# A change to a kernel

A Trainium2 kernel in raw Bass. Each change is traced through the code before it is run; then its result is given, and at the end why.

## The inputs

From the reference program:

~~~python
kernel_name = 'mk_vit_tower_postln_d1_tok_img256_r4_00bbb9'
~~~

The reference program's inputs, by name, type and shape:

~~~text
x: float32 [64, 64, 64, 1]
L0_tok_p_w: float32 [32, 3]
L0_tok_p_b: float32 [32]
L0_tok_fw: float32 [4, 2, 32, 32, 12, 12, 2]
L0_tok_w1_w: float32 [4, 32, 32]
L0_tok_w1_b: float32 [4, 32]
L0_tok_w2_w: float32 [4, 32, 32]
L0_tok_w2_b: float32 [4, 32]
L0_tok_q1_w: float32 [4, 32]
L0_tok_q1_b: float32 [4]
L0_tok_q2_w: float32 [1, 4]
L0_tok_q2_b: float32 [1]
L0_attn_Wq_comp: float32 [64, 64]
L0_attn_Wkv_comp: float32 [64, 64]
L0_attn_Wqc: float32 [64, 48]
L0_attn_Wqr: float32 [64, 16]
L0_attn_Wkc: float32 [64, 48]
L0_attn_Wkr: float32 [64, 16]
L0_attn_Wv: float32 [64, 64]
L0_ffn_router_w1: float32 [64, 32]
L0_ffn_router_b1: float32 [32]
L0_ffn_router_w2: float32 [32, 6]
L0_ffn_router_b2: float32 [6]
L0_ffn_expert_w1: float32 [6, 64, 64]
L0_ffn_expert_b1: float32 [6, 64]
L0_ffn_expert_w2: float32 [6, 64, 64]
L0_ffn_expert_b2: float32 [6, 64]
L0_ffn_expert_w3: float32 [6, 64, 64]
L0_ffn_expert_b3: float32 [6, 64]
~~~

## The kernel

This version passes the check below. Parts that the changes do not touch are left out, as marked.

~~~python
from contextlib import ExitStack
import numpy as np
import concourse.bass as bass
from concourse import mybir
F32 = mybir.dt.float32
F32R = mybir.dt.float32r
ALU = mybir.AluOpType
ACT = mybir.ActivationFunctionType
AX = mybir.AxisListType
B, S, C, L, NQ = 64, 64, 32, 4, 4
NKX, NKY = 24, 12
BP = B // 2
OG = C // 4
K6 = NKY // 2
PM = K6 * 2 * NKX
D, E, HID, RH = 64, 6, 64, 32
HR = 16
NEG = -3.0e38
LAYOUT = [("ident", 128), ("row_inv", 128), ("col_inv", 128), ("col_fwd", 64), ("row_fwd", 224),
          ("gx_part", 4), ("gy_row", 32), ("same", 16), ("rep", 128), ("pick_out", 128),
          ("gmodes", PM), ("quarter", 4), ("of_pair", BP),
          ("cos_q", 64), ("sin_q", 64), ("cos_k", 64), ("sin_k", 64), ("causal", 64), ("rank", 6), ("own", 16)]
AT = {}
for _name, _width in LAYOUT:
    AT[_name] = (sum(w for n, w in LAYOUT[:len(AT)]), _width)
NCONST = sum(w for _, w in LAYOUT)
def constants():
# ... lines 28 to 73 left out
    fields = np.stack([np.tile(grid[:, None], (1, S)), np.tile(grid[None], (S, 1)), np.ones((S, S))])
# ... lines 75 to 95 left out
    for n, m in (("cos", cos), ("sin", sin)):
        f[n + "_k"][:] = np.tile(m, (2, 1))
        f[n + "_q"][:] = np.tile(m, (2, 1)) / np.sqrt(D)
    f["causal"][:] = np.where(np.arange(64)[None] > (p % 64)[:, None], NEG, 0)
    f["rank"][:] = np.arange(E, 0, -1)
    f["own"][:] = p[:, None] // E == np.arange(16)
    return np.concatenate([f[n] for n, _ in LAYOUT], 1).astype(np.float32)
SMALL = [("px", 32), ("q1T", 4), ("w2n", L * 32), ("comps", 8), ("q1b", 1), ("q2", 1), ("q2b", 1),
         ("b1", L), ("w2b", L), ("WqcT", 64), ("WkvcT", 64), ("Wq", 64), ("Wqs", 64),
         ("Wk", 64), ("Wks", 64), ("Wv", 64), ("rw1", 32), ("rw2", 6), ("rb1", 1), ("rb2", 6),
         ("eb1", 3), ("eb2", 3), ("eb3", D)]
SAT = {}
for _name, _width in SMALL:
    SAT[_name] = (sum(w for n, w in SMALL[:len(SAT)]), _width)
NSMALL = sum(w for _, w in SMALL)
def program(nc, x, fw, w12, pT, small, ew, const, out):
    with ExitStack() as ctx:
        def sb(name, *shape, dtype=F32):
            return ctx.enter_context(nc.sbuf_tensor(name, [128, *shape], dtype))
        def sem(name):
            return ctx.enter_context(nc.semaphore(name))
        ps = ctx.enter_context(nc.psum_tensor("ps", [128, 8, 512], F32))
        cs = sb("cs", NCONST)
        sm = sb("sm", NSMALL)
        def K(name):
            a, w = AT[name]
            return cs[:, a:a + w]
        def W(name):
            a, w = SAT[name]
            return sm[:, a:a + w]
        H = sb("H", BP, K6, 2, NKX)
        Z = sb("Z", K6, NKX, BP, 2)
        G = sb("G", BP, 2, 4, 32)
        fws = sb("fws", K6 * NKX, 2, C)
        w1c = sb("w1c", 128)
        w2c = sb("w2c", 128)
        pbd = sb("pbd", 128)
        dc = sb("dc", K6, 2, NKX)
        qs_all = sb("qs_all", L, 2, 8, NQ)
        qs = sb("qs", 2, 8, NQ)
        Z1 = sb("Z1", K6, 2, 2, NKX)
        Zt = sb("Zt", OG, 2, 32, 2)
        V = sb("V", 2, OG, 128, dtype=F32R)
        ci = sb("ci", 2, 128, dtype=F32R)
        R = sb("R", 2, 32, 2, OG, 2)
        RT = sb("RT", 2, 2, 4, 2, 64)
        US = sb("US", OG, 128)
        U = sb("U", 2 * NKY, C)
        XS = sb("XS", NKY, 2, C)
        XT = sb("XT", PM)
        q1w2 = U[0:32, 0, 0:L * NQ]
        comp = sb("comp", 12)
        gxp = sb("gxp", 4)
        S0 = sb("S0", 4, 32)
        XN = R[:].rearrange("p a b c d e -> p (a b c d e)")
        XNT = RT[:].rearrange("p a b c d e -> p (a b c d e)")
        HC = Z1[:].rearrange("p a b c d -> p (a b c d)")[:, 0:PM]
        pb = Z1[:].rearrange("p a b c d -> p (a b c d)")[:, PM:PM + 128]
        PSEL = Z[:].rearrange("p a b c d -> p (a b c d)")[:, 0:BP * 128]
        load_s = sem("load_s")
        load_fw = sem("load_fw")
        load_w12 = sem("load_w12")
        load_p = sem("load_p")
        load_x = sem("load_x")
        load_xg = sem("load_xg")
        wr_zero = sem("wr_zero")
        w_neg = sem("w_neg")
        w1_neg = sem("w1_neg")
# ... lines 164 to 168 left out
        hc_ps = sem("hc_ps"); psel_ready = sem("psel_ready"); h0_ps = sem("h0_ps"); h0_sb = sem("h0_sb")
        g_init = sem("g_init")
        mix_pe = sem("mix_pe")
        z_act = sem("z_act"); z_dve = sem("z_dve")
        dc_ready = sem("dc_ready")
        h_whole = sem("h_whole")
        pe_w1 = sem("pe_w1"); pe_t = sem("pe_t"); pe_a = sem("pe_a"); pe_b = sem("pe_b")
        pe_c = sem("pe_c"); pe_tu = sem("pe_tu"); pe_d = sem("pe_d")
        pe_t2 = sem("pe_t2"); pe_w2 = sem("pe_w2"); pe_g = sem("pe_g")
        z1_re = sem("z1_re"); z1_im = sem("z1_im"); zt_0 = sem("zt_0"); zt_1 = sem("zt_1")
        v_first = sem("v_first"); v_rest = sem("v_rest")
        ci_first = sem("ci_first"); ci_rest = sem("ci_rest")
        r_ready = sem("r_ready"); us_ready = sem("us_ready"); rt_ready = sem("rt_ready"); u_ready = sem("u_ready")
        x_re = sem("x_re"); x_im = sem("x_im"); xt_ready = sem("xt_ready"); h_add = sem("h_add"); g_add = sem("g_add")
        stored = sem("stored")
        waited = sem("waited")
        tail_load = sem("tail_load")
        def r_part(h, q):
            return R[:].rearrange("p i g h o x -> p h o (i g) x")[:, h, 4 * q:4 * q + 4]
        def zt_copy(copy, half):
            src = ps[0:96, 4 + half, 0:384].rearrange("p (a g o) -> p g a o", g=2 * OG, o=2)
            return copy(Zt[0:96].rearrange("p g h a o -> p (g h) a o")[:, :, 12 * half:12 * half + 12, :], src)
        HB = (slice(0, 48), slice(64, 112))
        def xs_copy(copy, ri):
            return copy(XS[0:48, :, ri, :], ps[64 * ri:64 * ri + 48, 6, 0:384].rearrange("p (a c) -> p a c", c=C))
        block = ctx.enter_context(nc.Block())
        xg = x.rearrange("b (h t l z) (u y) o -> u z h l t b (y o)", h=2, t=8, l=2, u=2)
        Zf = Z[:].rearrange("p a b c d -> p (a b c d)")
        Hf = H[:].rearrange("p a b c d -> p (a b c d)")
        Ff = fws[:].rearrange("p a b c -> p (a b c)")
        NT = 16 * 128
        TOK, XTT, QT, KT = [Zf[:, NT * i:NT * i + NT] for i in range(4)]
        VT, PR, PT, Y1 = [Hf[:, NT * i:NT * i + NT] for i in range(4)]
        N1, N1T, T0, T1 = [Ff[:, NT * i:NT * i + NT] for i in range(4)]
        RHS = QT
        H1 = [KT[:, 512 * i:512 * i + 512] for i in range(3)]
        H2 = [VT[:, 512 * i:512 * i + 512] for i in range(3)]
        GP = PR[:, 0:1536]
        OUT = T0
# ... lines 208 to 224 left out
        T = {n: sem("t_" + n) for n in names}
        @block.sync
        def _(sp):
            sp.dma_start(XN.rearrange("p (b y) -> p b y", y=S), x.rearrange("(b i) x y o -> (i x) b (y o)", i=2)).then_inc(load_x, 16)
            sp.dma_start(cs[:], const).then_inc(load_s, 16)
            sp.dma_start(sm[:], small).then_inc(load_s, 16)
            sp.wait_ge(wr_zero, 1)
            for b in range(4):
                sp.dma_start(pbd[3 * b:3 * b + 3, 32 * b:32 * b + 32], pT).then_inc(load_p, 16)
            def layer_w12(l):
                for kyp in range(2):
                    for ri in range(2):
                        r = 64 * kyp + 32 * ri
                        sp.dma_start(w1c[r:r + 32, r:r + 32], w12[bass.ds(l, 1), 0, :, :].rearrange("a i o -> (a i) o")).then_inc(load_w12, 16)
                        sp.dma_start(w2c[r:r + 32, r:r + 32], w12[bass.ds(l, 1), 1, :, :].rearrange("a i o -> (a i) o")).then_inc(load_w12, 16)
            sp.dma_start(fws[:].rearrange("p a b c -> p (a b c)"), fw[0]).then_inc(load_fw, 16)
            layer_w12(0)
            with sp.Fori(0, L - 1) as l:
                sp.wait_ge(mix_pe, (l + 1) * 18)
                sp.dma_start(fws[:].rearrange("p a b c -> p (a b c)"), fw[bass.ds(l + 1, 1)].rearrange("a p n -> (a p) n")).then_inc(load_fw, 16)
                sp.wait_ge(pe_w2, (l + 1) * BP)
                layer_w12(l + 1)
            sp.wait_ge(mix_pe, L * 18)
            XG = fws[:].rearrange("p a b c -> p (a b c)")[:, 0:BP * 256].rearrange("p (b h l y) -> p h l b y", h=2, l=2, y=32)
            for q in range(NQ):
                for u in range(2):
                    for z in range(2):
                        for xh in range(2):
                            for xl in range(2):
                                r = 8 * u + 4 * z + q
                                sp.dma_start(XG[r:r + 113:16, xh, xl], xg[u, z, xh, xl]).then_inc(load_xg, 16)
            sp.wait_ge(T["zero"], 1)
            for e in range(E):
                r, q = slice(64 * (e % 2), 64 * (e % 2) + 64), 128 * (e // 2) + 64 * (e % 2)
                sp.dma_start(ew2[r, q:q + 64], ew[r, 384 + 64 * (e // 2):448 + 64 * (e // 2)]).then_inc(T["t_load"], 16)
                sp.dma_start(ew3[r, q:q + 64], ew[r, 576 + 64 * (e // 2):640 + 64 * (e // 2)]).then_inc(T["t_load"], 16)
            sp.wait_ge(pe_g, L * BP)
            sp.dma_start(ew1, ew[:, 0:384]).then_inc(T["t_load"], 16)
            od = out.rearrange("(h p i) x d -> p i x h d", p=2, i=2)
            ov = OUT.rearrange("p (h i d) -> p i h d", i=2, d=D)
            for n in range(8):
                i, j = n // 4, n % 4
                sp.wait_ge(T["y_sb"], n + 1)
                for p in range(2):
                    sp.dma_start(od[p, i][:, 4 * j:4 * j + 4], ov[64 * p:64 * p + 64, i, 4 * j:4 * j + 4]).then_inc(stored, 16)
            sp.wait_ge(stored, 16 * 16)
        @block.tensor
        def _(pe):
            mm = pe.matmul
            def own_wait():
                pe.sem_inc(waited, 1)
            pe.wait_ge(load_s, 32)
            for l in range(L):
                a = mm(ps[0:32, 0, 4 * l:4 * l + 4], W("w2n")[0:32, 32 * l:32 * l + 32], W("q1T")[0:32, :], start=True, stop=True)
            a.then_inc(setup_pe, 1)
            pe.wait_ge(setup_dve, 1)
            mm(ps[:, 1, 0:16], K("rep")[0:32, :], q1w2, start=True, stop=True)
            mm(ps[:, 2, 0:8], XT[0:32, 0:128], W("comps")[0:32, :], start=True, stop=True).then_inc(setup_pe, 1)
            for w, name in enumerate(("Wq", "Wqs", "Wk", "Wks", "Wv")):
                for i in range(2):
                    a = mm(ps[64 * i:64 * i + 64, 3, 64 * w:64 * w + 64], W("WqcT" if w < 2 else "WkvcT")[0:64, :], W(name)[0:64, :], start=True, stop=True)
            a.then_inc(T["w_ps"], 1)
            pe.wait_ge(load_x, 16)
            pe.wait_ge(setup_dve, 2)
            for j in range(4):
                for k in range(4):
                    c = 512 * j + 128 * k
                    a = pe.transpose(ps[:, j, 128 * k:128 * k + 128], XN[:, c:c + 128], K("ident"))
                a.then_inc(e_pe, 1)
            for j in range(4):
                pe.wait_ge((e_act, e_dve)[j % 2], j // 2 + 1)
                a = mm(ps[64 * (j % 2):64 * (j % 2) + 64, 4 + j // 2, :], K("col_fwd"), XNT[:, 512 * j:512 * j + 512], start=True, stop=True)
                if j % 2:
                    a.then_inc(e_pe, 1)
            for j in range(2):
                pe.wait_ge((e_act, e_dve)[j], 3)
                for k in range(4):
                    a = pe.transpose(ps[:, 6 + j, 128 * k:128 * k + 128], US[:, 4 * j + k, :], K("ident"))
                a.then_inc(e_pe, 1)
            pe.wait_ge(load_p, 64)
            mm(ps[:, 4, 0:PM], pbd[0:12, :], K("gmodes")[0:12, :], start=True, stop=True).then_inc(hc_ps, 1)
            pe.wait_ge(e_dve, 4)
            for j in range(2):
                a = mm(ps[0:112, 6, 0:384], K("row_fwd")[:, 112 * j:112 * j + 112],
                       U[:, NKY * j:NKY * j + NKY, :].rearrange("p a b -> p (a b)"), start=(j == 0), stop=(j == 1))
            a.then_inc(e_pe, 1)
            pe.wait_ge(e_dve, 5)
            pe.wait_ge(e_act, 4)
            xs = XS[0:48].rearrange("p (k a) b c -> p k (a b c)", a=2)
            for k in range(K6):
                a = pe.transpose(ps[:, 7, 48 * k:48 * k + 48], xs[:, k], K("ident")[0:48, 0:48])
            a.then_inc(e_pe, 1)
            pe.wait_ge(e_act, 5)
            pe.wait_ge(psel_ready, 1)
            for t in range(BP):
                if t >= 4:
                    pe.wait_ge(h0_sb, t - 3)
                mm(ps[:, t % 4, 0:PM], PSEL[:, 128 * t:128 * t + 128], XT[:, :], start=True, stop=True).then_inc(h0_ps, 1)
            def front(n, t):
                src = Z[:, :, :, bass.ds(t, 1), :]
                mm(ps[:, 4, 0:PM], w1c[:, :], src.rearrange("p k x a b -> p k (a b) x"), start=True, stop=True).then_inc(pe_w1, 1)
            def front_t(n):
                pe.wait_ge(z1_im, 4 * n + 4)
                for k in range(K6):
                    a = pe.transpose(ps[0:96, 4 + k // 3, 128 * (k % 3):128 * (k % 3) + 128],
                                     Z1[:, k].rearrange("p a b c -> p (a b c)"), K("ident"))
                a.then_inc(pe_t, 1)
            def front_a(n):
                pe.wait_ge(zt_0, n + 1)
                pe.wait_ge(zt_1, n + 1)
                for og in range(OG):
                    a = mm(ps[0:112, 4 + og // 4, 128 * (og % 4):128 * (og % 4) + 128],
                           Zt[0:96, og].rearrange("p h a b -> p (h a b)")[:, 0:112], K("row_inv")[0:96, :], start=True, stop=True)
                    if og % 4 == 3:
                        a.then_inc(pe_a, 1)
            def back1(n, q):
                for h in range(2):
                    pe.wait_ge(v_rest, 4 * n + 2 * q + h + 1)
                    if q == 1 and h == 1:
                        pe.wait_ge(g_add, n + 1)
                    for part in range(2):
                        a = mm(ps[:, 2 * q + h, :], ci[0:112, part, :],
                               V[0:112, h, 4 * q:4 * q + 4, :].rearrange("p a b -> p (a b)"), start=(part == 0), stop=(part == 1))
                    a.then_inc(pe_b, 1)
            def back2(n):
                pe.wait_ge(h_add, n + 1)
                for q in range(2):
                    pe.wait_ge(r_ready, 4 * n + 2 * q + 2)
                    own_wait()
                    for h in range(2):
                        a = mm(ps[64 * h:64 * h + 64, 6 + q, :], K("col_fwd"),
                               r_part(h, q), start=True, stop=True)
                    a.then_inc(pe_c, 1)
            def back3(n):
                for q in range(2):
                    pe.wait_ge(us_ready, 2 * n + q + 1)
                    for og in range(4):
                        a = pe.transpose(ps[:, 6 + q, 128 * og:128 * og + 128], US[:, 4 * q + og, :], K("ident"))
                    a.then_inc(pe_tu, 1)
            def back4(n):
                pe.wait_ge(u_ready, n + 1)
                for j in range(2):
                    a = mm(ps[0:112, 6, 0:384], K("row_fwd")[:, 112 * j:112 * j + 112],
                           U[:, NKY * j:NKY * j + NKY, :].rearrange("p a b -> p (a b)"), start=(j == 0), stop=(j == 1))
                a.then_inc(pe_d, 1)
            def grow(n):
                pe.wait_ge(rt_ready, 2 * n + 2)
                for v in range(2):
                    for xt in range(4):
                        a = mm(ps[32 * xt:32 * xt + 32, 3, 0:256], qs[:, v].rearrange("p a b -> p (a b)"),
                               RT[:, :, :, xt, v, :], start=(v == 0), stop=(v == 1))
                a.then_inc(pe_g, 1)
            def back5(n):
                pe.wait_ge(x_re, n + 1)
                pe.wait_ge(x_im, n + 1)
                own_wait()
                xs = XS[0:48].rearrange("p (k a) b c -> p k (a b c)", a=2)
                for k in range(K6):
                    a = pe.transpose(ps[:, 7, 48 * k:48 * k + 48], xs[:, k], K("ident")[0:48, 0:48])
                a.then_inc(pe_t2, 1)
            def back6(n):
                pe.wait_ge(xt_ready, n + 1)
                mm(ps[:, 6, 0:PM], w2c[:, :], XT[:, :], start=True, stop=True).then_inc(pe_w2, 1)
            with pe.Fori(0, L) as l:
                pe.wait_ge(h_whole, l + 1)
                pe.wait_ge(load_fw, l * 16 + 16)
                pe.wait_ge(w_neg, l * 2 + 2)
                for m in range(18):
# ... lines 393 to 395 left out
                    for s in range(8):
                        k, kxi = divmod(8 * m + s, NKX)
                        for kyp in range(2):
                            r = slice(64 * kyp, 64 * kyp + 64)
                            a = mm(ps[r, m % 4, 64 * s:64 * s + 64], fws[r, 8 * m + s].rearrange("p a b -> p (a b)"),
                                   H[r, :, k, :, kxi], start=True, stop=True)
                    a.then_inc(mix_pe, 1)
                pe.wait_ge(z_act, l * 9 + 9)
                pe.wait_ge(z_dve, l * 9 + 9)
                pe.wait_ge(q_cur, l + 1)
                pe.wait_ge(ci_rest, 1)
                pe.wait_ge(load_w12, l * 128 + 128)
                pe.wait_ge(w1_neg, l * 2 + 2)
# ... lines 409 to 436 left out
            for j in range(4):
# ... lines 438 to 449 left out
                a.then_inc(T["h_ps"], 1)
            def turn(j, bank0, src, ready, done):
                pe.wait_ge(ready, j + 1)
                for k in range(4):
                    c = 512 * j + 128 * k
                    a = pe.transpose(ps[:, bank0 + j, 128 * k:128 * k + 128], src[:, c:c + 128], K("ident"))
                a.then_inc(done, 1)
# ... lines 457 to 459 left out
            for j in range(4):
                if j >= 2:
                    pe.wait_ge(T["qk_mul"], 4 * j - 4)
                for w in range(4):
                    mm(ps[:, 4 * (j % 2) + w, :], wb[:, w, :], XTT[:, 512 * j:512 * j + 512], start=True, stop=True).then_inc(T["qk_ps"], 1)
            for j in range(4):
                pe.wait_ge(T["qk_mul"], 9 + j)
# ... lines 467 to 480 left out
            def values(j):
                pe.wait_ge(T["pt_sb"], j + 1)
                for k in range(4):
                    for i in range(2):
                        c = 512 * j + 128 * k + 64 * i
                        for p in range(2):
                            r = slice(64 * p, 64 * p + 64)
                            a = mm(ps[r, 4 + j, 128 * k + 64 * i:128 * k + 64 * i + 64], PT[r, c:c + 64], VT[r, c:c + 64], start=True, stop=True)
                a.then_inc(T["o_ps"], 1)
# ... lines 490 to 495 left out
            for j in range(4):
                if j < 3:
                    turn(j + 1, 0, N1, T["n1_sb"], T["nt_ps"])
                pe.wait_ge(T["nt_sb"], j + 1)
                mm(ps[0:64, 4 + j, :], wr1[:, :], N1T[:, 512 * j:512 * j + 512], start=True, stop=True).then_inc(T["rh_ps"], 1)
            pe.wait_ge(T["rh_sb"], 4)
            for g in range(16):
                a = mm(ps[:, 7, 12 * g:12 * g + 12], RHS[0:64, 128 * g:128 * g + 128], wr2[0:64].rearrange("p a b -> p (a b)"), start=True, stop=True)
            a.then_inc(T["lg_ps"], 1)
            pe.wait_ge(T["t_load"], 16 * 13)
            for n in range(8):
                i, j = n // 4, n % 4
                r = slice(64 * i, 64 * i + 64)
                for p in range(3):
                    m = 3 * n + p
                    if m >= 2:
                        pe.wait_ge(T["l1_sb"], m - 1)
                    mm(ps[:, m % 2, :], ew1[r, 128 * p:128 * p + 128], N1T[r, 512 * j:512 * j + 512], start=True, stop=True).then_inc(T["l1_ps"], 1)
                for p in range(3):
                    m = 3 * n + p
                    pe.wait_ge(T["l1_sb"], m + 1)
                    if m >= 2:
                        pe.wait_ge(T["l2_sb"], m - 1)
                    mm(ps[:, 2 + m % 2, :], ew2[:, 128 * p:128 * p + 128], H1[p], start=True, stop=True).then_inc(T["l2_ps"], 1)
                if n == 1:
                    pe.wait_ge(T["gate"], 1)
                    for k in range(2):
                        a = pe.transpose(ps[0:96, 7, 128 * k:128 * k + 128], gt[:, 0].rearrange("p a b -> p (a b)")[:, 96 * k:96 * k + 96], K("ident"))
                    a.then_inc(T["gt_ps"], 1)
                    pe.wait_ge(T["gt_sb"], 1)
                    pe.wait_ge(T["eb3_rdy"], 1)
                    for k in range(4):
                        if k:
                            pe.wait_ge(T["nb_sb"], k)
                        mm(ps[:, 7, :], gateT[:, 128 * (k // 2):128 * (k // 2) + 128], EB3[:, 512 * (k % 2):512 * (k % 2) + 512],
                           start=True, stop=True).then_inc(T["nb_ps"], 1)
                for p in range(3):
                    pe.wait_ge(T["l2_sb"], 3 * n + p + 1)
                    if n:
                        pe.wait_ge(T["l3_rd"], 3 * n - 2 + p)
                    for k in range(4):
                        a = mm(ps[:, 4 + p, 128 * k:128 * k + 128], H2[p][:, 128 * k:128 * k + 128], ew3[:, 128 * p:128 * p + 128],
                               start=True, stop=True)
                    a.then_inc(T["l3_ps"], 1)
        @block.scalar
        def _(act):
            cp = act.copy
            act.wait_ge(load_s, 32)
            cp(ci[:, 0, :], K("col_inv")).then_inc(ci_first, 1)
            for j in range(2):
                act.wait_ge(e_pe, 2 * j + 1)
                cp(XNT[:, 1024 * j:1024 * j + 512], ps[:, 2 * j, :]).then_inc(e_act, 1)
            act.wait_ge(e_pe, 5)
            cp(US[:, 0:4, :].rearrange("p a b -> p (a b)"), ps[:, 4, :]).then_inc(e_act, 1)
            act.wait_ge(e_pe, 9)
            xs_copy(act.copy, 1).then_inc(e_act, 1)
            act.wait_ge(e_pe, 10)
            cp(XT[:, :], ps[:, 7, 0:PM]).then_inc(e_act, 1)
            act.wait_ge(setup_dve, 2)
            cp(G[:].rearrange("p b i x y -> p (b i) (x y)"), S0[:].rearrange("p x y -> p (x y)").unsqueeze(1).to_broadcast([128, 2 * BP, 128])).then_inc(g_init, 1)
            act.wait_ge(load_fw, 16)
            for kyp in range(2):
                r = slice(64 * kyp + 32, 64 * kyp + 64)
                act.mul(fws[r, :, 0, :], fws[r, :, 0, :], -1.0).then_inc(w_neg, 1)
            def back_a(n):
                for q in range(2):
                    for h in range(2):
                        act.wait_ge(pe_b, 4 * n + 2 * q + h + 1)
                        act.activation(r_part(h, q), ps[:, 2 * q + h, :].rearrange("p (g a x) -> p g a x", g=4, x=2), ACT.Relu).then_inc(r_ready, 1)
            def back_b(n):
                for q in range(2):
                    act.wait_ge(pe_c, 2 * n + q + 1)
                    cp(US[:, 4 * q:4 * q + 4, :].rearrange("p a b -> p (a b)"), ps[:, 6 + q, :]).then_inc(us_ready, 1)
            def front_z(n):
                act.wait_ge(pe_t, n + 1)
                zt_copy(act.copy, 0).then_inc(zt_0, 1)
            def front_v(n):
                for q in range(2):
                    act.wait_ge(pe_a, 2 * n + q + 1)
                    for h in range(2):
                        cp(V[HB[h], h, 4 * q:4 * q + 4, :].rearrange("p a b -> p (a b)"), ps[HB[h], 4 + q, :]).then_inc(v_first, 1)
            def back_c(n):
                act.wait_ge(pe_d, n + 1)
                xs_copy(act.copy, 1).then_inc(x_im, 1)
                act.wait_ge(pe_t2, n + 1)
                cp(XT[:, :], ps[:, 7, 0:PM]).then_inc(xt_ready, 1)
            with act.Fori(0, L) as l:
                for m in range(0, 18, 2):
                    act.wait_ge(mix_pe, l * 18 + m + 1)
                    cp(Z[:].rearrange("p a b c d -> p (a b c d)")[:, 512 * m:512 * m + 512], ps[:, m % 4, :]).then_inc(z_act, 1)
                front_z(l * BP)
                front_v(l * BP)
                with act.Fori(0, BP - 1) as t:
                    n = l * BP + t
                    back_a(n)
                    back_b(n)
                    front_z(n + 1)
                    front_v(n + 1)
                    back_c(n)
                n = l * BP + (BP - 1)
                back_a(n)
                back_b(n)
                back_c(n)
            act.wait_ge(h_whole, L + 1)
            gf = G[:].rearrange("p a b c d -> p (a b c d)")
            act.wait_ge(T["relu_d"], 1)
            act.activation(gf[:, 6144:8192], gf[:, 6144:8192], ACT.Relu).then_inc(T["relu_a"], 1)
            for j in range(4):
                act.wait_ge(T["h_ps"], j + 1)
                act.activation(TOK[:, 512 * j:512 * j + 512], ps[:, 4 + j, :], ACT.Identity, bias=W("q2b")).then_inc(T["h_sb"], 1)
            for j in range(4):
                act.wait_ge(T["xt_ps"], j + 1)
                cp(XTT[:, 512 * j:512 * j + 512], ps[:, j, :]).then_inc(T["xt_sb"], 1)
            for j in range(4):
                act.wait_ge(T["v_ps"], j + 1)
                cp(VT[:, 512 * j:512 * j + 512], ps[:, j, :]).then_inc(T["v_sb"], 1)
            for j in range(4):
                act.wait_ge(T["s_sh"], j + 1)
                c = slice(512 * j, 512 * j + 512)
                act.activation(PR[:, c], T0[:, c], ACT.Exp).then_inc(T["p_exp"], 1)
            for j in range(4):
                act.wait_ge(T["pt_ps"], j + 1)
                cp(PT[:, 512 * j:512 * j + 512], ps[:, j, :]).then_inc(T["pt_sb"], 1)
            def ln_square(j):
                c = slice(512 * j, 512 * j + 512)
                act.wait_ge(T["ln_c"], j + 1)
                act.activation(T1[:, c], T0[:, c], ACT.Square).then_inc(T["ln_sq"], 1)
            def ln_root(j):
                g = slice(8 * j, 8 * j + 8)
                act.wait_ge(T["ln_v"], j + 1)
                act.activation(st[:, 2, g], st[:, 1, g], ACT.Sqrt).then_inc(T["ln_std"], 1)
# ... lines 627 to 631 left out
            for j in range(4):
                act.wait_ge(T["nt_ps"], j + 1)
                cp(N1T[:, 512 * j:512 * j + 512], ps[:, j, :]).then_inc(T["nt_sb"], 1)
            for j in range(4):
                act.wait_ge(T["rh_ps"], j + 1)
                act.activation(RHS[0:64, 512 * j:512 * j + 512], ps[0:64, 4 + j, :], ACT.Relu, bias=W("rb1")[0:64, :]).then_inc(T["rh_sb"], 1)
            def hidden(n):
                for p in range(3):
                    act.wait_ge(T["l1_ps"], 3 * n + p + 1)
                    act.activation(H1[p], ps[:, (3 * n + p) % 2, :], ACT.Relu, bias=W("eb1")[:, p:p + 1]).then_inc(T["l1_sb"], 1)
                for p in range(3):
                    act.wait_ge(T["l2_ps"], 3 * n + p + 1)
                    act.activation(H2[p], ps[:, 2 + (3 * n + p) % 2, :], ACT.Relu, bias=W("eb2")[:, p:p + 1]).then_inc(T["l2_sb"], 1)
# ... lines 645 to 650 left out
            act.wait_ge(T["gt_ps"], 1)
            cp(gateT, ps[0:96, 7, 0:256]).then_inc(T["gt_sb"], 1)
            for n in range(2, 8):
                hidden(n)
# ... lines 655 to 660 left out
        def _(ve):
            chain = [0]
            step = sem("ve_step")
            def then(ins):
                chain[0] += 1
                ins.then_inc(step, 1)
                ve.wait_ge(step, chain[0])
            tt, ts, cp = ve.tensor_tensor, ve.tensor_scalar, ve.tensor_copy
            ve.memset(dc[:], 0.0)
            ve.memset(Zt[:], 0.0)
            ve.memset(V[:].bitcast(F32), 0.0)
            ve.wait_ge(load_s, 32)
            cp(XT[0:32, 0:128].rearrange("p (a q) -> p a q", q=4), W("q1T")[0:32, :].unsqueeze(1).to_broadcast([32, 32, 4]))
            ve.wait_ge(ci_first, 1)
            tt(ci[:, 1, :], K("col_inv"), ci[:, 0, :], ALU.subtract).then_inc(ci_rest, 1)
            ve.wait_ge(setup_pe, 1)
            cp(q1w2, ps[0:32, 0, 0:16]).then_inc(setup_dve, 1)
            ve.wait_ge(setup_pe, 2)
            for l in range(L):
                tt(qs_all[:, l].rearrange("p v m q -> p (v m) q"), ps[:, 1, 4 * l:4 * l + 4].unsqueeze(1).to_broadcast([128, 16, 4]),
                   K("same").unsqueeze(2).to_broadcast([128, 16, 4]), ALU.mult)
            ve.wait_ge(T["w_ps"], 1)
            ve.wait_ge(wr_zero, 1)
            for i in range(2):
                r = slice(64 * i, 64 * i + 64)
                cp(wb[r, :, 64 * i:64 * i + 64], ps[r, 3, 0:320].rearrange("p (a b) -> p a b", a=5)).then_inc(T["w_rdy"], 1)
            then(cp(comp[:, 0:8], ps[:, 2, 0:8]))
            then(ve.reduce_sum(comp[:, 8:9], comp[:, 3:8], AX.X))
            then(tt(comp[:, 9:10], comp[:, 8:9], W("q1b"), ALU.add))
            then(ts(gxp[:, :], K("gx_part"), comp[:, 1:2], comp[:, 9:10], ALU.mult, ALU.add))
            for xr in range(4):
                a = ts(S0[:, xr, :], K("gy_row"), comp[:, 2:3], gxp[:, xr:xr + 1], ALU.mult, ALU.add)
            a.then_inc(setup_dve, 1)
            for j in range(2):
                ve.wait_ge(e_pe, 2 * j + 2)
                cp(XNT[:, 1024 * j + 512:1024 * j + 1024], ps[:, 2 * j + 1, :]).then_inc(e_dve, 1)
            ve.wait_ge(e_pe, 6)
            cp(US[:, 4:8, :].rearrange("p a b -> p (a b)"), ps[:, 5, :]).then_inc(e_dve, 1)
            dst = U[:].rearrange("p m (j h k o) -> p j h k o m", j=2, h=2, o=2)
            for j in range(2):
                ve.wait_ge(e_pe, 7 + j)
                src = ps[:, 6 + j, :].rearrange("p (k h m) -> p k h m", k=4, h=2)
                for h in range(2):
                    a = cp(dst[:, j, h], src[:, :, h, 0:48].rearrange("p k (o m) -> p k o m", o=2))
            a.then_inc(e_dve, 1)
            ve.wait_ge(hc_ps, 1)
            cp(HC, ps[:, 4, 0:PM])
            ve.wait_ge(e_pe, 9)
            xs_copy(cp, 0).then_inc(e_dve, 1)
            then(tt(pb.rearrange("p (a c) -> p a c", a=4), K("quarter").unsqueeze(2).to_broadcast([128, 4, 32]),
                    W("px").unsqueeze(1).to_broadcast([128, 4, 32]), ALU.mult))
# ... lines 712 to 714 left out
            for t in range(BP):
                ve.wait_ge(h0_ps, t + 1)
                tt(H[:, t].rearrange("p a b c -> p (a b c)"), ps[:, t % 4, 0:PM], HC, ALU.add).then_inc(h0_sb, 1)
            ve.wait_ge(g_init, 1)
            ve.wait_ge(h0_sb, BP)
            ve.sem_inc(g_add, 1)
            ve.sem_inc(h_add, 1)
            ve.sem_inc(h_whole, 1)
            def z1(n):
                ve.wait_ge(pe_w1, n + 1)
                tt(Z1[:, :, 0].rearrange("p k i x -> p k (i x)"), ps[:, 4, 0:PM].rearrange("p (k m) -> p k m", k=K6),
                   dc[:].rearrange("p k i x -> p k (i x)"), ALU.add).then_inc(z1_re, 1)
                ve.wait_ge(z1_re, n + 1)
                for kyp in range(2):
                    j0, j1 = slice(64 * kyp, 64 * kyp + 32), slice(64 * kyp + 32, 64 * kyp + 64)
                    cp(Z1[j1, :, 1].rearrange("p k i x -> p k (i x)"), Z1[j0, :, 0].rearrange("p k i x -> p k (i x)")).then_inc(z1_im, 1)
                    ts(Z1[j0, :, 1].rearrange("p k i x -> p k (i x)"), Z1[j1, :, 0].rearrange("p k i x -> p k (i x)"),
                       -1.0, None, ALU.mult).then_inc(z1_im, 1)
            def turn_r(n, i):
                if i == 0:
                    ve.wait_ge(r_ready, 4 * n + 4)
                ve.transpose(RT[:, i].rearrange("p a b c d -> p (a b c d)"), R[:, i].rearrange("p a b c d -> p (a b c d)")).then_inc(rt_ready, 1)
            def front_z(n):
                ve.wait_ge(pe_t, n + 1)
                zt_copy(cp, 1).then_inc(zt_1, 1)
            def front_v(n, q):
                for h in range(2):
                    ve.wait_ge(v_first, 4 * n + 2 * q + h + 1)
                    tt(V[HB[1 - h], h, 4 * q:4 * q + 4, :].rearrange("p a b -> p (a b)"), ps[HB[h], 4 + q, :],
                       V[HB[h], h, 4 * q:4 * q + 4, :].rearrange("p a b -> p (a b)"), ALU.subtract).then_inc(v_rest, 1)
            def back_u(n):
                for q in range(2):
                    ve.wait_ge(pe_tu, 2 * n + q + 1)
                    src = ps[:, 6 + q, :].rearrange("p (g h m) -> p g h m", g=4, h=2)
                    dst = U[:].rearrange("p m (g h o) -> p g h o m", g=OG, h=2)
                    for h in range(2):
                        ins = cp(dst[:, 4 * q:4 * q + 4, h], src[:, :, h, 0:48].rearrange("p g (o m) -> p g o m", o=2))
                ins.then_inc(u_ready, 1)
            def back_x(n):
                ve.wait_ge(pe_d, n + 1)
                xs_copy(cp, 0).then_inc(x_re, 1)
            def back_g(n, t):
                ve.wait_ge(pe_g, n + 1)
                gd = G[:, bass.ds(t, 1)].rearrange("p a i x y -> p (a i x y)")
                tt(gd, gd, ps[:, 3, 0:256], ALU.add).then_inc(g_add, 1)
            def back_h(n, t):
                ve.wait_ge(pe_w2, n + 1)
                hd = H[:, bass.ds(t, 1)].rearrange("p a k i x -> p (a k i x)")
                tt(hd, hd, ps[:, 6, 0:PM], ALU.add).then_inc(h_add, 1)
            with ve.Fori(0, L) as l:
                ve.wait_ge(h_whole, l + 1)
                ts(dc[:, 0, :, 0], W("b1")[:, bass.ds(l, 1)].to_broadcast([128, 2]), float(S), None, ALU.mult).then_inc(dc_ready, 1)
                for m in range(1, 18, 2):
                    ve.wait_ge(mix_pe, l * 18 + m + 1)
                    cp(Z[:].rearrange("p a b c d -> p (a b c d)")[:, 512 * m:512 * m + 512], ps[:, m % 4, :]).then_inc(z_dve, 1)
                ve.wait_ge(dc_ready, l + 1)
                z1(l * BP)
                front_z(l * BP)
                front_v(l * BP, 0)
                front_v(l * BP, 1)
                with ve.Fori(0, BP - 1) as t:
                    n = l * BP + t
                    z1(n + 1)
                    turn_r(n, 0)
                    front_z(n + 1)
                    back_u(n)
                    turn_r(n, 1)
                    front_v(n + 1, 0)
                    back_x(n)
                    back_g(n, t)
                    front_v(n + 1, 1)
                    back_h(n, t)
                n = l * BP + (BP - 1)
                turn_r(n, 0)
                turn_r(n, 1)
                back_u(n)
                back_x(n)
                back_g(n, BP - 1)
                back_h(n, BP - 1)
                ve.wait_ge(h_add, l * BP + BP + 1)
                hdc = H[0:32, :, 0, :, 0]
                ve.scalar_tensor_tensor(out=hdc, in0=W("w2b")[0:32, bass.ds(l, 1)].unsqueeze(2).to_broadcast([32, BP, 2]), scalar=float(S), in1=hdc,
                                        op0=ALU.mult, op1=ALU.add).then_inc(h_whole, 1)
            ve.wait_ge(h_whole, L + 1)
            gf = G[:].rearrange("p a b c d -> p (a b c d)")
            ve.wait_ge(load_xg, 16 * 64)
            c = slice(6144, 8192)
            ve.scalar_tensor_tensor(out=gf[:, c], in0=Ff[:, c], scalar=comp[:, 0:1], in1=gf[:, c], op0=ALU.mult, op1=ALU.add).then_inc(T["relu_d"], 1)
            b8 = [128, 8, 64]
            for j in range(4):
                c = slice(512 * j, 512 * j + 512)
                for w in range(4):
                    dst = (QT, T0, KT, T1)[w][:, c].rearrange("p (a b) -> p a b", b=64)
                    ve.wait_ge(T["qk_ps"], 4 * j + w + 1)
                    tt(dst, ps[:, 4 * (j % 2) + w, :].rearrange("p (a b) -> p a b", b=64),
                       K(("cos_q", "sin_q", "cos_k", "sin_k")[w]).unsqueeze(1).to_broadcast(b8), ALU.mult).then_inc(T["qk_mul"], 1)
            ve.wait_ge(T["qk_sb"], 8)
            for j in range(4):
# ... lines 813 to 816 left out
                then(ve.reduce_max(st[:, 0, 8 * j:8 * j + 8], t0, AX.X))
                tt(t0, t0, st[:, 0, 8 * j:8 * j + 8].unsqueeze(2).to_broadcast(b8), ALU.subtract).then_inc(T["s_sh"], 1)
            for j in range(4):
                c = slice(512 * j, 512 * j + 512)
# ... lines 821 to 825 left out
            def norm_1(j):
                c, g = slice(512 * j, 512 * j + 512), slice(8 * j, 8 * j + 8)
                y3, t3 = [v[:, c].rearrange("p (a b) -> p a b", b=64) for v in (Y1, T0)]
                ve.wait_ge(T["o_ps"], j + 1)
                then(tt(Y1[:, c], ps[:, 4 + j, :], TOK[:, c], ALU.add))
                then(ve.reduce_sum(st[:, 0, g], y3, AX.X))
                then(ts(st[:, 0, g], st[:, 0, g], 1.0 / D, None, ALU.mult))
                tt(t3, y3, st[:, 0, g].unsqueeze(2).to_broadcast(b8), ALU.subtract).then_inc(T["ln_c"], 1)
            def norm_2(j):
                g = slice(8 * j, 8 * j + 8)
                ve.wait_ge(T["ln_sq"], j + 1)
                then(ve.reduce_sum(st[:, 1, g], T1[:, 512 * j:512 * j + 512].rearrange("p (a b) -> p a b", b=64), AX.X))
                ts(st[:, 1, g], st[:, 1, g], 1.0 / D, 1e-5, ALU.mult, ALU.add).then_inc(T["ln_v"], 1)
            def norm_3(j):
                c, g = slice(512 * j, 512 * j + 512), slice(8 * j, 8 * j + 8)
                n3, t3 = [v[:, c].rearrange("p (a b) -> p a b", b=64) for v in (N1, T0)]
                ve.wait_ge(T["ln_std"], j + 1)
                then(ve.reciprocal(st[:, 3, g], st[:, 2, g]))
                tt(n3, t3, st[:, 3, g].unsqueeze(2).to_broadcast(b8), ALU.mult).then_inc(T["n1_sb"], 1)
# ... lines 845 to 858 left out
            def per_token(v):
                return v.unsqueeze(2).to_broadcast(b6)
# ... lines 861 to 863 left out
            then(ve.reduce_max(gm[:, 0], lg, AX.X))
            tt(lg, lg, per_token(gm[:, 0]), ALU.subtract).then_inc(T["lg_sh"], 1)
            ve.wait_ge(T["lg_exp"], 1)
            then(ve.reduce_sum(gm[:, 0], ex, AX.X))
            then(ve.reciprocal(gm[:, 1], gm[:, 0]))
            then(tt(pr, ex, per_token(gm[:, 1]), ALU.mult))
            def pick(p, best, sel):
                then(ve.reduce_max(best, p, AX.X))
                then(tt(tmp, p, per_token(best), ALU.is_equal))
                then(tt(tmp, tmp, rank, ALU.mult))
                then(ve.reduce_max(gm[:, 5], tmp, AX.X))
                then(tt(sel, tmp, per_token(gm[:, 5]), ALU.is_equal))
            pick(pr, gm[:, 0], sel1)
            then(ve.scalar_tensor_tensor(out=pr, in0=sel1, scalar=-2.0, in1=pr, op0=ALU.mult, op1=ALU.add))
            pick(pr, gm[:, 1], sel2)
            tt(gm[:, 2], gm[:, 1], gm[:, 0], ALU.subtract).then_inc(T["g_dif"], 1)
            ve.wait_ge(T["g_exp"], 1)
            then(ts(gm[:, 4], gm[:, 3], 1.0, None, ALU.add))
# ... lines 882 to 897 left out
            def out_3(n):
                i, j = n // 4, n % 4
                ve.wait_ge(T["lo_std"], n + 1)
                then(ve.reciprocal(so[:, 3, n], so[:, 2, n]))
                tt(ov[:, 4 * j:4 * j + 4, i], y1v[:, 4 * j:4 * j + 4, i], so[:, 3, n].unsqueeze(2).to_broadcast(b4), ALU.mult).then_inc(T["y_sb"], 1)
# ... lines 903 to 927 left out
        def _(po):
# ... lines 929 to 971 left out
            for j in range(3):
                c = slice(2048 * j, 2048 * j + 2048)
                po.tensor_scalar(Ff[:, c], Ff[:, c], comp[:, 0:1], None, ALU.mult).then_inc(T["relu_x"], 1)
                po.wait_ge(T["relu_x"], 2 * j + 1)
                po.wait_ge(g_add, (L - 1) * BP + 8 * (j + 1) + 1)
                po.tensor_tensor(gf[:, c], gf[:, c], Ff[:, c], ALU.add).then_inc(T["relu_x"], 1)
                po.wait_ge(T["relu_x"], 2 * j + 2)
# ... lines 979 to 989 left out
def kernel(**inputs):
# ... lines 991 to 1002 left out
    def put(name, v, r0=0):
        c, width = SAT[name]
        v = np.asarray(v).reshape(-1, width)
        small[r0:r0 + v.shape[0], c:c + width] = v
    put("px", np.tile(t["p_w"][:, 0], (128, 1)))
# ... lines 1008 to 1010 left out
    put("q1b", np.tile(t["q1_b"], 32))
    put("q2", np.tile(t["q2_w"][0], 32))
    put("q2b", np.tile(t["q2_b"], 128))
# ... lines 1014 to 1026 left out
    put("rb2", np.tile(ff["router_b2"], (128, 1)))
    put("eb1", ff["expert_b1"].reshape(3, 128).T)
    put("eb2", ff["expert_b2"].reshape(3, 128).T)
    put("eb3", np.tile(ff["expert_b3"], (16, 1)))
    e1 = np.tile(ff["expert_w1"].transpose(1, 0, 2).reshape(D, E * HID), (2, 1))
# ... lines 1032 to 1037 left out
    for name, v in arrays.items():
        v = np.ascontiguousarray(v)
        maps["in_" + name] = v
        args.append(nc.dram_tensor("in_" + name, v.shape, mybir.dt.from_np(v.dtype), kind="ExternalInput").ap())
    o = nc.dram_tensor("out_0", (B, S, S), F32, kind="ExternalOutput").ap()
# ... lines 1043 to 1046 left out
~~~

## The check

Each version is built for the chip and then run in the instruction-level simulator with its race detector on. The run must end, and the outputs must be finite and agree with the reference within bounds. A version can fail by a data race, a semaphore race, a deadlock, NaN or inf, wrong values, a read of memory that it has not written, or a refusal by the build. The simulator fills memory that was never written with NaN and refuses most reads of bytes that still belong to an earlier tile.

## Change 1, to the kernel above

~~~diff
--- before.py
+++ after.py
@@ -140,14 +140,16 @@
         R = sb("R", 2, 32, 2, OG, 2)
         RT = sb("RT", 2, 2, 4, 2, 64)
         US = sb("US", OG, 128)
-        U = sb("U", 2 * NKY, C)
+        U = [sb(name, 2 * NKY, C, dtype=F32R) for name in ("u_first", "u_rest")]
+        rf = sb("rf", 2, 224, dtype=F32R)
         XS = sb("XS", NKY, 2, C)
         XT = sb("XT", PM)
-        q1w2 = U[0:32, 0, 0:L * NQ]
+        q1w2 = Z1[0:32].rearrange("p a b c d -> p (a b c d)")[:, PM + 128:PM + 128 + L * NQ]
         comp = sb("comp", 12)
         gxp = sb("gxp", 4)
         S0 = sb("S0", 4, 32)
         XN = R[:].rearrange("p a b c d e -> p (a b c d e)")
+        UX = XN[:, 0:2 * NKY * BP].rearrange("p (m b) -> p m b", b=BP)
         XNT = RT[:].rearrange("p a b c d e -> p (a b c d e)")
         HC = Z1[:].rearrange("p a b c d -> p (a b c d)")[:, 0:PM]
         pb = Z1[:].rearrange("p a b c d -> p (a b c d)")[:, PM:PM + 128]
@@ -178,8 +180,8 @@
         z1_re = sem("z1_re"); z1_im = sem("z1_im"); zt_0 = sem("zt_0"); zt_1 = sem("zt_1")
         v_first = sem("v_first"); v_rest = sem("v_rest")
         ci_first = sem("ci_first"); ci_rest = sem("ci_rest")
-        r_ready = sem("r_ready"); us_ready = sem("us_ready"); rt_ready = sem("rt_ready"); u_ready = sem("u_ready")
-        x_re = sem("x_re"); x_im = sem("x_im"); xt_ready = sem("xt_ready"); h_add = sem("h_add"); g_add = sem("g_add")
+        r_ready = sem("r_ready"); us_ready = sem("us_ready"); rt_ready = sem("rt_ready"); u_first = sem("u_first"); u_rest = sem("u_rest")
+        x_ready = sem("x_ready"); xt_ready = sem("xt_ready"); h_add = sem("h_add"); g_add = sem("g_add")
         stored = sem("stored")
         waited = sem("waited")
         tail_load = sem("tail_load")
@@ -188,6 +190,9 @@
         def zt_copy(copy, half):
             src = ps[0:96, 4 + half, 0:384].rearrange("p (a g o) -> p g a o", g=2 * OG, o=2)
             return copy(Zt[0:96].rearrange("p g h a o -> p (g h) a o")[:, :, 12 * half:12 * half + 12, :], src)
+        def u_parts(q, h):
+            src = ps[:, 6 + q, :].rearrange("p (g h m) -> p g h m", g=4, h=2)[:, :, h, 0:48].rearrange("p g (o m) -> p g o m", o=2)
+            return src, [u[:].rearrange("p m (g h o) -> p g h o m", g=OG, h=2)[:, 4 * q:4 * q + 4, h] for u in U]
         HB = (slice(0, 48), slice(64, 112))
         def xs_copy(copy, ri):
             return copy(XS[0:48, :, ri, :], ps[64 * ri:64 * ri + 48, 6, 0:384].rearrange("p (a c) -> p a c", c=C))
@@ -306,7 +311,7 @@
             pe.wait_ge(e_dve, 4)
             for j in range(2):
                 a = mm(ps[0:112, 6, 0:384], K("row_fwd")[:, 112 * j:112 * j + 112],
-                       U[:, NKY * j:NKY * j + NKY, :].rearrange("p a b -> p (a b)"), start=(j == 0), stop=(j == 1))
+                       UX[:, NKY * j:NKY * j + NKY, :].rearrange("p a b -> p (a b)"), start=(j == 0), stop=(j == 1))
             a.then_inc(e_pe, 1)
             pe.wait_ge(e_dve, 5)
             pe.wait_ge(e_act, 4)
@@ -359,13 +364,14 @@
                 for q in range(2):
                     pe.wait_ge(us_ready, 2 * n + q + 1)
                     for og in range(4):
-                        a = pe.transpose(ps[:, 6 + q, 128 * og:128 * og + 128], US[:, 4 * q + og, :], K("ident"))
+                        a = pe.transpose(ps[:, 6 + q, 128 * og:128 * og + 112], US[0:112, 4 * q + og, :], K("ident")[0:112, 0:112])
                     a.then_inc(pe_tu, 1)
             def back4(n):
-                pe.wait_ge(u_ready, n + 1)
+                pe.wait_ge(u_rest, 4 * n + 4)
                 for j in range(2):
-                    a = mm(ps[0:112, 6, 0:384], K("row_fwd")[:, 112 * j:112 * j + 112],
-                           U[:, NKY * j:NKY * j + NKY, :].rearrange("p a b -> p (a b)"), start=(j == 0), stop=(j == 1))
+                    for f, u in ((0, 0), (1, 0), (0, 1)):
+                        a = mm(ps[0:112, 6, 0:384], rf[:, f, 112 * j:112 * j + 112],
+                               U[u][:, NKY * j:NKY * j + NKY, :].rearrange("p a b -> p (a b)"), start=(j == f == u == 0), stop=(j == 1 and u == 1))
                 a.then_inc(pe_d, 1)
             def grow(n):
                 pe.wait_ge(rt_ready, 2 * n + 2)
@@ -375,8 +381,7 @@
                                RT[:, :, :, xt, v, :], start=(v == 0), stop=(v == 1))
                 a.then_inc(pe_g, 1)
             def back5(n):
-                pe.wait_ge(x_re, n + 1)
-                pe.wait_ge(x_im, n + 1)
+                pe.wait_ge(x_ready, 2 * n + 2)
                 own_wait()
                 xs = XS[0:48].rearrange("p (k a) b c -> p k (a b c)", a=2)
                 for k in range(K6):
@@ -541,7 +546,8 @@
         def _(act):
             cp = act.copy
             act.wait_ge(load_s, 32)
-            cp(ci[:, 0, :], K("col_inv")).then_inc(ci_first, 1)
+            cp(ci[:, 0, :], K("col_inv"))
+            cp(rf[:, 0, :], K("row_fwd")).then_inc(ci_first, 1)
             for j in range(2):
                 act.wait_ge(e_pe, 2 * j + 1)
                 cp(XNT[:, 1024 * j:1024 * j + 512], ps[:, 2 * j, :]).then_inc(e_act, 1)
@@ -569,6 +575,12 @@
             def front_z(n):
                 act.wait_ge(pe_t, n + 1)
                 zt_copy(act.copy, 0).then_inc(zt_0, 1)
+            def back_u(n):
+                for q in range(2):
+                    act.wait_ge(pe_tu, 2 * n + q + 1)
+                    for h in range(2):
+                        src, (first, rest) = u_parts(q, h)
+                        cp(first, src).then_inc(u_first, 1)
             def front_v(n):
                 for q in range(2):
                     act.wait_ge(pe_a, 2 * n + q + 1)
@@ -576,7 +588,8 @@
                         cp(V[HB[h], h, 4 * q:4 * q + 4, :].rearrange("p a b -> p (a b)"), ps[HB[h], 4 + q, :]).then_inc(v_first, 1)
             def back_c(n):
                 act.wait_ge(pe_d, n + 1)
-                xs_copy(act.copy, 1).then_inc(x_im, 1)
+                for ri in range(2):
+                    xs_copy(act.copy, ri).then_inc(x_ready, 1)
                 act.wait_ge(pe_t2, n + 1)
                 cp(XT[:, :], ps[:, 7, 0:PM]).then_inc(xt_ready, 1)
             with act.Fori(0, L) as l:
@@ -590,11 +603,13 @@
                     back_a(n)
                     back_b(n)
                     front_z(n + 1)
+                    back_u(n)
                     front_v(n + 1)
                     back_c(n)
                 n = l * BP + (BP - 1)
                 back_a(n)
                 back_b(n)
+                back_u(n)
                 back_c(n)
             act.wait_ge(h_whole, L + 1)
             gf = G[:].rearrange("p a b c d -> p (a b c d)")
@@ -672,7 +687,8 @@
             ve.wait_ge(load_s, 32)
             cp(XT[0:32, 0:128].rearrange("p (a q) -> p a q", q=4), W("q1T")[0:32, :].unsqueeze(1).to_broadcast([32, 32, 4]))
             ve.wait_ge(ci_first, 1)
-            tt(ci[:, 1, :], K("col_inv"), ci[:, 0, :], ALU.subtract).then_inc(ci_rest, 1)
+            tt(ci[:, 1, :], K("col_inv"), ci[:, 0, :], ALU.subtract)
+            tt(rf[:, 1, :], K("row_fwd"), rf[:, 0, :], ALU.subtract).then_inc(ci_rest, 1)
             ve.wait_ge(setup_pe, 1)
             cp(q1w2, ps[0:32, 0, 0:16]).then_inc(setup_dve, 1)
             ve.wait_ge(setup_pe, 2)
@@ -696,7 +712,7 @@
                 cp(XNT[:, 1024 * j + 512:1024 * j + 1024], ps[:, 2 * j + 1, :]).then_inc(e_dve, 1)
             ve.wait_ge(e_pe, 6)
             cp(US[:, 4:8, :].rearrange("p a b -> p (a b)"), ps[:, 5, :]).then_inc(e_dve, 1)
-            dst = U[:].rearrange("p m (j h k o) -> p j h k o m", j=2, h=2, o=2)
+            dst = UX.rearrange("p m (j h k o) -> p j h k o m", j=2, h=2, o=2)
             for j in range(2):
                 ve.wait_ge(e_pe, 7 + j)
                 src = ps[:, 6 + j, :].rearrange("p (k h m) -> p k h m", k=4, h=2)
@@ -744,15 +760,10 @@
                        V[HB[h], h, 4 * q:4 * q + 4, :].rearrange("p a b -> p (a b)"), ALU.subtract).then_inc(v_rest, 1)
             def back_u(n):
                 for q in range(2):
-                    ve.wait_ge(pe_tu, 2 * n + q + 1)
-                    src = ps[:, 6 + q, :].rearrange("p (g h m) -> p g h m", g=4, h=2)
-                    dst = U[:].rearrange("p m (g h o) -> p g h o m", g=OG, h=2)
                     for h in range(2):
-                        ins = cp(dst[:, 4 * q:4 * q + 4, h], src[:, :, h, 0:48].rearrange("p g (o m) -> p g o m", o=2))
-                ins.then_inc(u_ready, 1)
-            def back_x(n):
-                ve.wait_ge(pe_d, n + 1)
-                xs_copy(cp, 0).then_inc(x_re, 1)
+                        ve.wait_ge(u_first, 4 * n + 2 * q + h + 1)
+                        src, (first, rest) = u_parts(q, h)
+                        tt(rest, src, first, ALU.subtract).then_inc(u_rest, 1)
             def back_g(n, t):
                 ve.wait_ge(pe_g, n + 1)
                 gd = G[:, bass.ds(t, 1)].rearrange("p a i x y -> p (a i x y)")
@@ -780,7 +791,6 @@
                     back_u(n)
                     turn_r(n, 1)
                     front_v(n + 1, 0)
-                    back_x(n)
                     back_g(n, t)
                     front_v(n + 1, 1)
                     back_h(n, t)
@@ -788,7 +798,6 @@
                 turn_r(n, 0)
                 turn_r(n, 1)
                 back_u(n)
-                back_x(n)
                 back_g(n, BP - 1)
                 back_h(n, BP - 1)
                 ve.wait_ge(h_add, l * BP + BP + 1)
~~~

### Trace

1. Hunks in order.
   - U becomes two F32R tiles [128, 24, 32]. rf [128, 2, 224] F32R is new. q1w2 moves into Z1 and UX is a view of R.
   - u_ready becomes u_first and u_rest. x_re and x_im become x_ready. The helper u_parts reads banks 6 and 7.
   - The prologue row transform reads UX.
   - back3 transposes 112 rows. back4 does six F32R matmuls into bank 6.
   - back5 waits on x_ready.
   - ACT writes rf part 0, gains back_u, and does both xs_copy calls. DVE writes rf part 1.
   - DVE back_u writes only the rest, and back_x is gone.

2. Space. Printed tiles before, in bytes: cs 6584, sm 2984, H 36864, Z 36864, G 32768, fws 36864, w1c/w2c/pbd 1536, dc 1152, qs_all 1024, qs 256, Z1 2304, Zt 4096, V 8192, ci 1024, R 8192, RT 8192, US 4096, U 3072, XS 3072, XT 1152, comp/gxp/S0 576. The sum is 200864. The change adds 3072 for the second U and 1792 for rf, giving 205728. The Trainium skill gives about 208 KiB usable, so about 7,100 are left. wb (640 floats, 2560 bytes if it is a tile) and st, so, gm and others are declared in left-out lines. The total cannot be formed; the visible part fits.

3. q1w2. Z1 has 6*2*2*24 = 576 columns. HC takes 0..287, pb takes 288..415, q1w2 takes 416..431. The write `cp(q1w2, ps[0:32, 0, 0:16])` increments setup_dve, and PE waits for 1 before the rep matmul. The first z1 write to Z1 comes after DVE's `ve.wait_ge(setup_pe, 2)`. That increment is on the matmul after the reader, and the Trainium skill's TensorE page says matmuls complete in program order. Closed.

4. UX. It is XN columns 0..767, 24 by 32. Do the x values still matter when DVE writes it? PE's transposes of XN raise e_pe to 4, and DVE writes UX only after e_pe reaches 7. The two j, two h, four k, two o and 24 m values cover all 768 columns. PE reads after `pe.wait_ge(e_dve, 4)`: increments are two XNT copies, one US copy, one for UX, so 4 is right. ACT's first write into R waits for pe_b, issued later on PE. Closed on printed lines.

5. rf. ACT copies ci part 0, then rf part 0, whose completion increments ci_first. DVE waits for 1 and writes ci part 1 and rf part 1. The increment ci_rest is on the second, and PE waits on it in the layer loop, after the mix matmuls and before back1 and back4. The two first instructions now carry no increment of their own. Each is followed on the same strict FIFO queue by the signalling one, of comparable or larger size. The F32R output matches the ci construction. The DVE subtract reads an ACT result, so no same-engine read-after-write exists. Closed.

6. back3. US[0:112, og, :] is 112 rows by 128 columns, identity 112 by 112, output [128, 112] at columns 128*og. The reader takes h*64 + 0..47, at most column 111. Columns 112..127 are never read. All 128 output partitions are written, so both U tiles are full before a 128-row contraction.

7. u_parts shapes. The source is [128, 4, 2, 24]. The destination from "p m (g h o)" with g=8, h=2, o=2 and slice 4q..4q+3 at h is [128, 4, 2, 24], steps 4, 1, 32. The subtract has three free dimensions. The Trainium skill calls the tensor_tensor layout three 3-D patterns, and partitions are carried apart, so three free dimensions fit. Only one input is in PSUM. Closed.

8. back4 arithmetic. The order of (f, u) is (0,0), (1,0), (0,1) for j=0 and j=1. `start=(j == f == u == 0)` is true once, at the first. Stop is true only at j=1, u=1, the last. The result is rf0*U0 + rf1*U0 + rf0*U1, leaving out a product of two remainders, which is second order. Both operands are F32R, the moving width is 384, and the output is within one bank. Values should hold.

9. Counts. For n=0, ACT makes four u_first increments, and DVE waits for 1, 2, 3, 4 and makes four u_rest; PE waits for 4. For n=17, waits are 69..72 and PE waits for 72. For n=127 PE waits for 512. x_ready gets two per n and PE waits for 2n+2. Each has a single incrementing engine. Nothing printed waits on the removed names.

10. Deadlock question: ACT back_u(n) sits before front_v(n+1). DVE already required pe_tu(n) between front_z(n+1) and front_v(n+1). ACT now has the same order. pe_tu(n) needs us_ready from ACT back_b(n), earlier on ACT. PE's loop order is left out, but v_rest(n+1) already depended on pe_tu(n) through DVE, and no printed PE wait uses v_first. ACT back_c(n) kept its place. At n=31 of a layer ACT runs a, b, u, c and DVE runs both turns then u. No new cycle appears.

11. Removed pe_d wait on DVE. Can DVE back_u(n+1) overwrite U[1] while back4(n) reads it? DVE back_h(n) waits for pe_w2 at n+1, and back6(n) waits for xt_ready, which ACT raises only after pe_d and pe_t2 of n. So it is ordered. ACT's write of U[0] at n+1 follows its own `act.wait_ge(pe_d, n + 1)`. PE had waited for u_rest 4n+4, so DVE's reads of U[0] are also over. XS rewritten by ACT follows pe_t2(n). Closed.

12. Bank 6 and 7 writes against readers. back4 overwrites bank 6 after u_rest 4n+4. Each rest waited for its first, so both engines are done. back5 writes bank 7 later. back2(n+1) waits for h_add, after all of these.

13. Two readers of one bank. After u_first for q=0, h=0, ACT goes on to h=1 in bank 6 while DVE reads h=0 in bank 6, both on all 128 partitions. Nothing orders them. The Trainium skill's PSUM page says two different engines reading one bank and quadrant together raise PSUM_COLLISION on the chip. The passing front_v pair avoids this: ACT is on partitions 64..111 when DVE reads 0..47. On silicon this is a true hazard. The bytes are only read, so it is no conflict of values. Whether the simulator's detector counts read with read is not shown. This remains open and is the strongest suspicion.

14. Names. The tensor and the semaphore are both called "u_first", and likewise "u_rest". They are different kinds of object; a shared name space is not shown. Any use of U as one tile in left-out lines would break, but none can be seen.

15. Weighing. Write orderings, counts, shapes and arithmetic close. The riskiest new write is U[0] at n+1, closed by ACT's pe_d wait in back_c. The unordered reads of banks 6 and 7 are possible trouble only if read pairs are flagged as bank conflicts. The forecast is a pass, with that reservation and the unseen allocations.

Verdict before the run: it passes the check (chance of passing: 64 in 100).

### Result

The version failed with a data race.

~~~text
PsumBankConflict: PSUM bank conflict (core 0): DVE READ(ps) and the earlier Activation READ(ps) both use PSUM bank 6, partitions 0-31, and nothing orders them: the earlier instruction is Activation instruction #33 and engine DVE is only synchronized with Activation instructions through #32.
Prior Instruction I-1655 : ACT TensorCopy out=[dt.float32r@u_first_set+2:[[768, 128], [4, 4], [1, 2], [32, 24]]] in=[dt.float32@ps_set+3136:[[4096, 128], [128, 4], [1, 48]]]  update:S[u_first]++1
Current Instruction I-2182 : DVE TensorTensor wait:S[u_first]>=R[DVE_tmp_2179] out=[dt.float32r@u_rest_set:[[768, 128], [4, 4], [1, 2], [32, 24]]] in=[dt.float32@ps_set+3072:[[4096, 128], [128, 4], [1, 48]], dt.float32r@u_first_set:[[768, 128], [4, 4], [1, 2], [32, 24]]] op=AluOpType.subtract  update:S[u_rest]++1
~~~

## Trying a fix

Step 13 found it: Activation #33 is the h=1 copy (ps+3136), while DVE, synchronized through #32, reads h=0 (ps+3072), both in bank 6. The same wait exposes bank 7. DVE must wait for both of ACT's copies of a bank.

~~~diff
--- before.py
+++ after.py
@@ -761,6 +761,6 @@
             def back_u(n):
                 for q in range(2):
+                    ve.wait_ge(u_first, 4 * n + 2 * q + 2)
                     for h in range(2):
-                        ve.wait_ge(u_first, 4 * n + 2 * q + h + 1)
                         src, (first, rest) = u_parts(q, h)
                         tt(rest, src, first, ALU.subtract).then_inc(u_rest, 1)
~~~

The counts become 4n+2 for bank 6 and 4n+4 for bank 7, so both ACT reads of a bank precede DVE's first. ACT's next bank 6 read follows pe_d, which needs u_rest 4n+4. ACT's back_u waits for nothing from DVE between these increments, so no cycle arises. A left-out PE order or the dropped second-order product could still hide a later fault, but the printed counts close. Chance of passing: 88 in 100.

The patched version passed the check.

The run confirms that waiting for both of ACT's copies of a bank removes the conflict, and that no other fault the check can find stands behind it; the patched version was not run on a chip. It is a cure. It gives up only the overlap of DVE's first subtract with ACT's second copy in the same bank; ACT may still read bank 7 while DVE reads bank 6.

## Why change 1 failed

The deciding rule is the Trainium skill's PSUM page: two engines on one bank and quadrant at once conflict, reads against reads included, whatever the columns. Before the change DVE alone copied these transposes out. The page measured ScalarE-read with VectorE-read raising `PSUM_COLLISION` and mostly wrong data, so the overlap would harm a chip too (this kernel on a chip: not run).

The trace in hindsight. Step 13 found the exact pair, bank and missing order, and named the chip hazard. Its sentence "Whether the simulator's detector counts read with read is not shown" was fair, since the printed check names a data race but no PSUM bank conflict. The error was in step 15, which turned that open point into a forecast of a pass. The rule cited in step 13 counts reads against reads as an error, so the unordered pair should have weighed as a likely failure. Step 13's "it is no conflict of values" holds only for the order of the two reads: by the same page, reads that collide on a chip mostly return wrong data.

Step 13's comparison with `front_v` was sound: `HB` puts ACT on partitions 64 to 111 while DVE reads 0 to 47, so the quadrants differ.

Step 12 looked only at later writes. "Each rest waited for its first" orders DVE's h=0 subtract after ACT's h=0 copy, but not after ACT's h=1 copy.

Step 14 left the shared names open; the message shows `u_first_set` beside `S[u_first]`, so the build accepted them. Step 2's sums and step 9's counts recount correctly.

To carry over. When two engines use one PSUM bank, as in an evacuation split in halves between ScalarE and VectorE, check each wait against every access the other engine makes to that bank and quadrant, reads included. A wait for one's own half is enough only if the halves lie in different quadrants or banks, or if something else orders the two engines' accesses.
